# Graph attention layer, weighted source sums, feed-forward and batch-norm stages

A Trainium2 kernel in raw Bass, and a series of changes to it. Each change is traced through the code, then its result is given.

The kernel runs a graph network over 3125 nodes and 50000 edges, with edges handled as 104 batches of four 128-edge items. In `attention`, Pool gathers source rows into a ring of four `G` buffers, DVE builds `edge_node` masks, PE turns them into PSUM banks 0 and 1, and ACT copies these into `node_edge`. DVE and ACT then form the exponential edge scores, PE sums the messages per tile into banks 4 to 7, and DVE adds them into `A`. In `sum_by_source`, ACT stages `key`, PE and DVE build `same` and `weight_node`, PE forms the sums, and Pool scatters them with an accumulating DMA at the rows in `rowid`. Every engine runs its own stream, and semaphores counted per batch order them; `batches` peels the first batches and loops over the rest, while `Steps` keeps DVE's own count in `dve`.

## The inputs

The reference program's inputs, by name, type and shape:

~~~text
x: float32 [3125, 256]
src: int32 [50000]
dst: int32 [50000]
edge_weight: float32 [50000]
L0_gnn_W: float32 [256, 256]
L0_gnn_att_src: float32 [4, 64]
L0_gnn_att_dst: float32 [4, 64]
L0_gnn_bias: float32 [256]
L0_gnn_ln_gamma: float32 [256]
L0_gnn_ln_beta: float32 [256]
L0_ffn_attention_mask: float32 [8, 1, 1, 128]
L0_ffn_wr: float32 [256, 1]
L0_ffn_br: float32 [1]
L0_ffn_w1: float32 [256, 1024]
L0_ffn_b1: float32 [1024]
L0_ffn_w2: float32 [1024, 256]
L0_ffn_b2: float32 [256]
L1_gnn_eps: float32 [1]
L1_gnn_W1: float32 [256, 256]
L1_gnn_b1: float32 [256]
L1_gnn_g1: float32 [256]
L1_gnn_be1: float32 [256]
L1_gnn_W2: float32 [256, 256]
L1_gnn_b2: float32 [256]
L1_gnn_g2: float32 [256]
L1_gnn_be2: float32 [256]
L1_ffn_Wr: float32 [256, 8]
L1_ffn_br: float32 [8]
L1_ffn_W1: float32 [8, 256, 512]
L1_ffn_b1: float32 [8, 512]
L1_ffn_W2: float32 [8, 512, 256]
L1_ffn_b2: float32 [8, 256]
L1_ffn_gamma: float32 [256]
L1_ffn_beta: float32 [256]
~~~

## The kernel

This version passes the check below. Parts that the changes do not touch are left out, as marked.

~~~python
import concourse.bass as bass
from concourse import mybir
from contextlib import ExitStack
F32 = mybir.dt.float32
I32 = mybir.dt.int32
U32 = mybir.dt.uint32
ALU = mybir.AluOpType
ACT = mybir.ActivationFunctionType
AX = mybir.AxisListType
ds = bass.ds
P = 128
N = 3125
D = 256
KD = D // P
E = 50000
NT = -(-N // P)
NPAD = NT * P
TAIL = N - (NT - 1) * P
TC = 5
NC = NT // TC
CW = TC * P
HALF = CW // 2
HEADS = 4
FH = D // HEADS
HID = 1024
MH = HID // P
EXPERTS = 8
FE = 512
SLOPE = 0.2
EPS = 1e-5
KEPT = int(0.5 * N) - 1
CAPACITY = float(-(-N * 5 // (4 * EXPERTS)))
HEADROOM = 60.0
EROWS = -(-E // P)
LAST = E - (EROWS - 1) * P
GR4 = 4
FIELDS = 4
BATCH = 4
RING = 4
BODY = 2 * RING
NBATCH = 104
ITEMS = NBATCH * BATCH
ITEMPAD = ITEMS + RING * BATCH
BUCKETED = GR4 * P
CAP = 64.0
ROUND = 12582912.0
MSG = D + HEADS
SPARE = NPAD - 1
ROWS = NPAD + P
TABLES = BATCH
assert EROWS + NT - 1 <= ITEMS <= GR4 * P and ITEMPAD <= GR4 * P and NBATCH % BODY == 0 and NT == NC * TC
assert HEADROOM < CAP
FREE = 1
class Steps:
    def __init__(self, eng, sem):
        self.eng, self.sem, self.n, self.base = eng, sem, 0, None
    def value(self):
        return self.n if self.base is None else self.base + self.n
    def __call__(self, ins):
        ins.then_inc(self.sem, 1)
        self.n += 1
    def wait(self):
        self.eng.wait_ge(self.sem, self.value())
    def begin(self, i, per):
        self.before, self.per, self.base, self.n = self.n, per, i * per + self.n, 0
    def end(self, trips):
        assert self.n == self.per, (self.n, self.per)
        self.n, self.base = self.before + trips * self.per, None
def build(nc, x, src, dst, edge_weight, g0_W, g0_as, g0_ad, g0_bias, g0_gamma, g0_beta, f0_wr, f0_br,
# ... lines 70 to 72 left out
    with ctx:
        def sb(name, shape, dt=F32):
            return ctx.enter_context(nc.sbuf_tensor(name, shape, dt))
        def sem(name):
            return ctx.enter_context(nc.semaphore(name))
        htab = nc.dram_tensor("htab", [NPAD, MSG], F32).ap()
        etab = nc.dram_tensor("etab", [BUCKETED + ITEMS, P * FIELDS], F32).ap()
        ttab = nc.dram_tensor("ttab", [GR4 * P], I32).ap()
        sum1 = nc.dram_tensor("sum1", [TABLES * ROWS, D], F32).ap()
        wtab = nc.dram_tensor("wtab", [NPAD], F32).ap()
        X = sb("X", [P, NT, D])
        XN = sb("XN", [P, NT, D])
# ... lines 85 to 87 left out
        HN = R1[:, :].rearrange("p (t c) -> p t c", t=NT)
        A = R2[:, 0:NT * MSG].rearrange("p (t c) -> p t c", t=NT)
        B = R3[:, :].rearrange("p (t c) -> p t c", t=NT)
        H1 = R1[:, 0:KD * NPAD].rearrange("p (k n) -> p k n", k=KD)
        H2 = R3[:, 0:KD * NPAD].rearrange("p (k n) -> p k n", k=KD)
        Z = R2[:, 0:NT * D].rearrange("p (t c) -> p t c", t=NT)
# ... lines 94 to 156 left out
        def taker(of, limit):
            at = [0]
            def part(n):
                at[0] += n
                assert at[0] <= limit
                return of[:, at[0] - n:at[0]]
            return part
# ... lines 164 to 176 left out
        G = [part(BATCH * MSG).rearrange("p (u c) -> p u c", u=BATCH) for _ in range(RING)]
# ... lines 178 to 180 left out
        part = taker(ht, MH * CW)
        weight_node = [part(BATCH * P).rearrange("p (u n) -> p u n", u=BATCH) for _ in range(2)]
        node_src = [part(BATCH * P).rearrange("p (u e) -> p u e", u=BATCH) for _ in range(2)]
        M = [part(BATCH * D).rearrange("p (u c) -> p u c", u=BATCH) for _ in range(2)]
        xcf = xc[:, :, :].rearrange("p t c -> p (t c)")
        same = [xcf[:, j * BATCH * P:(j + 1) * BATCH * P].rearrange("p (u e) -> p u e", u=BATCH) for j in range(2)]
        earlier = xcf[:, 2 * BATCH * P:2 * BATCH * P + P]
        ez = [sb(f"ez{h}", [P, BATCH, HEADS]) for h in range(2)]
        gat = [sb(f"gat{j}", [P, BATCH], I32) for j in range(RING)]
        key = [sb(f"key{h}", [P, BATCH]) for h in range(2)]
        rowid = [sb(f"rowid{h}", [P, BATCH], I32) for h in range(2)]
        es = sb("es", [P, 3, BATCH])
        PS = ctx.enter_context(nc.psum_tensor("PS", [P, 8, 512], F32))
        PSF = PS[:, :, :].rearrange("p b c -> p (b c)")
        names = """x_in idx_clear idx_in watt_in vec_in f0w_in gw_in r1_in zero_set zeroed ones_set ident_set
            const_set iota_set dve stat var_ready std_ready norm_done xc_ready xt_read xt_ready wext_ready
            rec_ready order_max order_known flag_ready at_least_ready rows_counted item_row_ready rec_stored got_in
            dloc_ready fields_turned fields_kept tileT_done tileT_ready tiles_stored tiles_in
# ... lines 199 to 210 left out
        block = ctx.enter_context(nc.Block())
        def nodes(ap):
            return ap.rearrange("(t p) c -> p t c", p=P)
        def on_all(ap):
            return ap.rearrange("(o c) -> o c", o=1).to_broadcast([P, ap.shape[0]])
        def batches(eng, run, step=None, per=0):
            for j in range(BODY):
                run(j, j % RING, j // RING)
            with eng.Fori(1, NBATCH // BODY) as i:
                if step:
                    step.begin(i - 1, BODY * per)
                for j in range(BODY):
                    run(i * BODY + j, j % RING, i * (BODY // RING) + j // RING)
                if step:
                    step.end(NBATCH // BODY - 1)
        def after(b, n):
            return not isinstance(b, int) or b >= n
        def items(b):
            return ds(b * BATCH, BATCH)
        @block.sync
        def _(sp):
# ... lines 232 to 310 left out
        def _(pool):
# ... lines 312 to 318 left out
            pool.iota(number[:, :], pattern=[[P, GR4]], base=0, channel_multiplier=1,
                      allow_small_or_imprecise_dtypes=True).then_inc(s["iota_set"], 1)
            pool.memset(ident[:, :], 1.0).then_inc(s["ones_set"], 1)
            pool.memset(lower[:, :], 1.0).then_inc(s["ones_set"], 1)
            pool.memset(ones[:, :], 1.0).then_inc(s["const_set"], 1)
            pool.wait_ge(s["ones_set"], 2)
            pool.affine_select(out=ident[:, :], in_=ident[:, :], compare_op=ALU.is_equal, fill=0.0, base=0,
# ... lines 326 to 328 left out
            pool.iota(spare_row[:, :], pattern=[[0, 1]], base=NPAD, channel_multiplier=1,
                      allow_small_or_imprecise_dtypes=True).then_inc(s["const_set"], 1)
            pool.iota(table_of[:, :], pattern=[[ROWS, BATCH]], base=0, channel_multiplier=0,
                      allow_small_or_imprecise_dtypes=True).then_inc(s["const_set"], 1)
            pool.memset(small[:, 2:3], EPS).then_inc(s["const_set"], 1)
            pool.iota(iota[:, :], pattern=[[1, P]], base=0, channel_multiplier=0,
                      allow_small_or_imprecise_dtypes=True).then_inc(s["const_set"], 1)
            pool.wait_ge(s["order_max"], 1)
            pool.partition_all_reduce(unsorted[:, 1:2], unsorted[:, 0:1], P, bass.bass_isa.ReduceOp.max).then_inc(s["order_known"], 1)
            def chunks(stage, source, kept):
                with pool.Fori(0, NC) as i:
                    pool.wait_ge(s["xt_read"], i + (NC * stage + FREE))
                    pool.wait_ge(*kept)
                    pool.tensor_copy(xc[:, :, :], source[:, ds(i * TC, TC), :]).then_inc(s["xc_ready"], 1)
            def hold():
                pool.sem_inc(s["pool_held"], 1)
            pool.wait_ge(s["rec_stored"], 16 * 5)
            pool.wait_ge(s["flag_ready"], 1)
            flag = pool.value_load(unsortedI[0:1, 0:1])
            with pool.If(flag > 0):
                pool.wait_ge(s["place_ready"], 1)
                spots = etab.rearrange("r (e f) -> (r e) f", f=FIELDS)
                recs = rec.rearrange("p g e f -> p (g e) f")
                with pool.Fori(0, BUCKETED) as c:
                    pool.tensor_copy(put_at[:, :], placeI[:, ds(c, 1)]).then_inc(s["put_set"], 1)
                    pool.tensor_copy(put_rec[:, :].unsqueeze(1), recs[:, ds(c, 1), :]).then_inc(s["put_set"], 1)
                    pool.wait_ge(s["put_set"], c * 2 + 2)
                    hold()
                    pool.indirect_dma_start(spots, bass.IndirectOffsetOnAxis(ap=put_at[:, 0:1], axis=0),
                                            put_rec[:, :], None).then_inc(s["put_done"], 16)
                    pool.wait_ge(s["put_done"], c * 16 + 16)
            pool.wait_ge(s["item_row_ready"], 1)
            for g in range(GR4):
# ... lines 362 to 365 left out
            pool.wait_ge(s["amax_ready"], 1)
            pool.partition_all_reduce(gmax[:, :], amax[:, :], P, bass.bass_isa.ReduceOp.max).then_inc(s["gmax_ready"], 1)
            def gather(b, j, n):
                pool.wait_ge(s["staged"], b + 1)
                if after(b, RING):
                    pool.wait_ge(s["tile_summed"], (b - (RING - 1)) * BATCH)
                hold()
                for u in range(BATCH):
                    pool.indirect_dma_start(G[j][:, u, :], None, htab,
                                            bass.IndirectOffsetOnAxis(ap=gat[j][:, u:u + 1], axis=0)
                                            ).then_inc(gathered[j], 16)
            pool.wait_ge(s["h_stored"], 16)
            batches(pool, gather)
            chunks(1, XN, (s["norm_done"], 3 * NT))
            def scatter(b, j, n):
                for u in range(BATCH):
                    if after(b, 1):
                        pool.wait_ge(added[u], b * 16)
                    pool.wait_ge(s["sums_kept"], b * BATCH + (u + 1))
                    pool.wait_ge(s["row_ready"], b + 1)
                    hold()
                    pool.indirect_dma_start(sum1, bass.IndirectOffsetOnAxis(ap=rowid[j % 2][:, u:u + 1], axis=0),
                                            M[j % 2][:, u, :], None, compute_op=ALU.add).then_inc(added[u], 16)
# ... lines 389 to 393 left out
        def _(act):
            stds = [0]
            HT = ht[:, :].rearrange("p (m c) -> p m c", m=MH)
            def apart():
                act.wait_ge(s["const_set"], 6)
            def std():
                stds[0] += 1
                act.wait_ge(s["const_set"], 6)
                act.wait_ge(s["var_ready"], stds[0])
                act.activation(rstd[:, :], var[:, :], ACT.Sqrt, bias=small[:, 2:3]).then_inc(s["std_ready"], 1)
            def turned(i, stage, used, before):
                act.wait_ge(s["xt_read"], i + (NC * stage + 1 + FREE))
                act.wait_ge(s[used], before + FREE)
                act.activation(xt[:, :, :].rearrange("p k c -> p (k c)"), PSF[:, 0:KD * CW],
                               ACT.Copy).then_inc(s["xt_ready"], 1)
            for q in ("xt_ready", "h1_kept", "h2_kept"):
                act.sem_inc(s[q], FREE)
# ... lines 411 to 413 left out
            for f, to in enumerate((srcT, dloc, ewT)):
                act.wait_ge(s["fields_turned"], f + 1)
                act.activation(to[:, :], PS[:, f, 0:ITEMPAD], ACT.Copy).then_inc(s["fields_kept"], 1)
            act.preload_act_table(ACT.Exp)
            act.wait_ge(s["shift_ready"], 2)
            act.activation(exs[:, :, :], zb[:, :, :], ACT.Exp).then_inc(s["exs_ready"], 1)
            def stage_gather(b, j):
                act.wait_ge(s["fields_kept"], 3)
                act.activation(gat[j][:, :], srcT[:, items(b)], ACT.Copy).then_inc(s["staged"], 1)
            def keep_spread(b, h):
                act.wait_ge(s["turned"], b + 1)
                act.activation(node_edge[h], PS[:, h, :].rearrange("p (u e) -> p u e", u=BATCH),
                               ACT.Copy).then_inc(s["node_edge_kept"], 1)
            for j in range(RING):
                stage_gather(j, j)
            keep_spread(0, 0)
            def attention(b, j, n):
                act.wait_ge(s["ex_in"], b + 1)
                act.activation(G[j][:, :, D:MSG], ez[j % 2][:, :, :], ACT.Exp).then_inc(s["ex_out"], 1)
                stage_gather(b + RING, j)
                keep_spread(b + 1, 1 - j % 2)
            batches(act, attention)
            std()
            std()
            def ffn(stage, j, func, loaded):
                act.preload_act_table(func)
                act.wait_ge(*loaded)
                groups = 2 * MH
                with act.Fori(0, NC) as i:
                    turned(i, stage, "hid_done", i * groups + j * NC * groups)
                    for g in range(groups):
                        m, half = g // 2, g % 2
                        act.wait_ge(s["hid_done"], i * groups + (j * NC * groups + g + 1 + FREE))
                        act.activation(HT[:, m, half * HALF:(half + 1) * HALF], PS[:, 3 + g % 2, 0:HALF], func,
                                       bias=b1s[:, m:m + 1]).then_inc(s["hid_kept"], 1)
            ffn(1, 0, ACT.Gelu_apprx_tanh, (s["f0w_in"], 48))
            std()
            def stage_key(b, h):
                act.wait_ge(s["fields_kept"], 3)
                act.activation(key[h][:, :], srcT[:, items(b)], ACT.Copy).then_inc(s["key_staged"], 1)
            stage_key(0, 0)
            def sum_by_source(b, j, n):
                h = j % 2
                if after(b, 1):
                    act.wait_ge(s["row_ready"], b)
                stage_key(b + 1, 1 - h)
                act.wait_ge(s["node_src_done"], b + 1)
                act.activation(node_src[h], PS[:, 2 + h, :].rearrange("p (u e) -> p u e", u=BATCH),
                               ACT.Copy).then_inc(s["node_src_kept"], 1)
                for u in range(BATCH):
                    if after(b, 2):
                        act.wait_ge(added[u], (b - 1) * 16)
                    act.wait_ge(s["summed"], b * BATCH + (u + 1))
                    act.activation(M[h][:, u, :], PS[:, 4 + u, 0:D], ACT.Copy).then_inc(s["sums_kept"], 1)
            batches(act, sum_by_source)
            act.wait_ge(s["gw_in"], 16 * 8)
# ... lines 470 to 477 left out
            def bn_std(n):
                act.wait_ge(s["bnv_ready"], KD * n)
                act.activation(bsc[:, 0, :], bmv[:, :, 1], ACT.Sqrt, bias=small[:, 2:3]).then_inc(s["bnstd_ready"], 1)
            def bn_relu(i, n, of, ready):
                for m in range(KD):
                    act.wait_ge(s["bn_ready"], n)
                    act.activation(xt[:, m, :], of[:, m, ds(i * CW, CW)], ACT.Relu, bias=bsc[:, 2, m:m + 1],
                                   scale=bsc[:, 1, m:m + 1]).then_inc(s[ready], 1)
# ... lines 486 to 509 left out
        def _(pe):
            HT = ht[:, :].rearrange("p (m c) -> p m c", m=MH)
            def turn(i, stage):
                pe.wait_ge(s["xc_ready"], i + (NC * stage + 1))
                pe.wait_ge(s["xt_ready"], i + (NC * stage + FREE))
                for k in range(KD):
                    for u in range(TC):
                        c = k * CW + u * P
                        mm = pe.transpose(PSF[:, c:c + P], xc[:, u, k * P:(k + 1) * P], ident[:, :])
                mm.then_inc(s["xt_read"], 1)
                pe.wait_ge(s["xt_ready"], i + (NC * stage + 1 + FREE))
            for q in ("xt_read", "proj_done", "hid_done", "h1_done", "h2_done", "back_done"):
                pe.sem_inc(s[q], FREE)
            pe.wait_ge(s["const_set"], 6)
            pe.wait_ge(s["at_least_ready"], 1)
            for j in range(GR4):
                for g in range(GR4):
                    mm = pe.matmul(PS[:, 7, j:j + 1], at_least[:, g, j * P:(j + 1) * P], ones[:, 0:1],
                                   start=(g == 0), stop=(g == GR4 - 1))
            mm.then_inc(s["rows_counted"], 1)
            pe.wait_ge(s["flag_ready"], 1)
            flag = pe.value_load(unsortedI[0:1, 0:1])
            with pe.If(flag > 0):
                pe.wait_ge(s["bucket_counted"], 1)
                pe.matmul(PS[:, 6, 0:NT], ones[:, :], bk[:, 0, :], start=True, stop=True)
                pe.matmul(PS[:, 5, 0:NT], lower[:, :], bk[:, 0, :], start=True, stop=True).then_inc(s["bucket_summed"], 1)
            pe.wait_ge(s["ident_set"], 1)
            pe.wait_ge(s["wext_ready"], 4)
            with pe.Fori(0, NC) as i:
                turn(i, 0)
                pe.wait_ge(s["proj_kept"], i * TC + FREE)
                for u in range(TC):
                    for k in range(KD):
                        mm = pe.matmul(PS[:, 3 + u, 0:MSG + HEADS], xt[:, k, u * P:(u + 1) * P], wext[:, k, :],
                                       start=(k == 0), stop=(k == KD - 1))
                    mm.then_inc(s["proj_done"], 1)
            pe.wait_ge(s["proj_kept"], NT + FREE)
            pe.wait_ge(s["dloc_ready"], 1)
            for f in range(3):
                for g in range(GR4):
                    mm = pe.transpose(PS[:, f, g * P:(g + 1) * P], got[:, g, :, f], ident[:, :])
                mm.then_inc(s["fields_turned"], 1)
            pe.transpose(PS[0:GR4, 3, 0:P], item_tile[:, :], ident[:, :]).then_inc(s["tileT_done"], 1)
            tile_regs = [pe.alloc_register(f"pe_tile{u}") for u in range(BATCH)]
            def load_tiles(b):
                pe.load(tile_regs, tiles[0:1, items(b)])
                return [pe.snap(r, min_val=0, max_val=NT - 1) for r in tile_regs]
            def spread(b, j):
                h = j % 2
                pe.wait_ge(s["edge_node_ready"], b + 1)
                for u in range(BATCH):
                    mm = pe.transpose(PS[:, h, u * P:(u + 1) * P], edge_node[j][:, u, :], ident[:, :])
                mm.then_inc(s["turned"], 1)
                t = load_tiles(b)
                pe.wait_ge(s["node_edge_kept"], b + 1)
                for u in range(BATCH):
                    mm = pe.matmul(PS[:, 2 + h, u * 2 * HEADS:(u + 1) * 2 * HEADS], node_edge[h][:, u, :],
                                   qn[:, ds(t[u], 1), :], start=True, stop=True)
                mm.then_inc(s["spread"], 1)
            pe.wait_ge(s["fields_kept"], 3)
            pe.wait_ge(s["tiles_in"], 16)
            spread(0, 0)
            def attention(b, j, n):
                spread(b + 1, (j + 1) % RING)
                pe.wait_ge(s["msg_ready"], b + 1)
                for u in range(BATCH):
                    if after(b, 1):
                        pe.wait_ge(s["tile_added"], (b - 1) * BATCH + (u + 1))
                    pe.matmul(PS[:, 4 + u, 0:MSG], edge_node[j][:, u, :], G[j][:, u, :],
                              start=True, stop=True).then_inc(s["tile_summed"], 1)
            batches(pe, attention)
            pe.wait_ge(s["wlog_ready"], 1)
            pe.transpose(PS[0:NT, 7, 0:P], wl[:, :], ident[:, :]).then_inc(s["wlT_done"], 1)
            def ffn(stage, j, loaded):
                for q in loaded:
                    pe.wait_ge(*q)
                groups = 2 * MH
                with pe.Fori(0, NC) as i:
                    turn(i, stage)
                    for g in range(groups):
                        m, half = g // 2, g % 2
                        if g >= 2:
                            pe.wait_ge(s["hid_kept"], i * groups + (j * NC * groups + g - 1))
                        for k in range(KD):
                            mm = pe.matmul(PS[:, 3 + g % 2, 0:HALF], w1s[:, k, m * P:(m + 1) * P],
                                           xt[:, k, half * HALF:(half + 1) * HALF], start=(k == 0), stop=(k == KD - 1))
                        mm.then_inc(s["hid_done"], 1)
                    pe.wait_ge(s["hid_kept"], i * groups + (j * NC * groups + groups))
                    for u in range(TC):
                        pe.wait_ge(s["y_kept"], i * TC + (j * NT + max(0, u - 2) + FREE))
                        for m in range(MH):
                            mm = pe.matmul(PS[:, 5 + u % 3, 0:D], HT[:, m, u * P:(u + 1) * P], w2s[:, m, :],
                                           start=(m == 0), stop=(m == MH - 1))
                        mm.then_inc(s["y_done"], 1)
            pe.wait_ge(s["wlT_ready"], 1)
            ffn(1, 0, ((s["f0w_in"], 48),))
            def row_of(b, h):
                pe.wait_ge(s["key_staged"], b + 1)
                for u in range(BATCH):
                    mm = pe.matmul(PS[:, h, u * P:(u + 1) * P], key[h][:, u:u + 1].to_broadcast([P, P]),
                                   ident[:, :], start=True, stop=True)
                mm.then_inc(s["rowed"], 1)
            row_of(0, 0)
            def sum_by_source(b, j, n):
                h = j % 2
                if after(b, 1):
                    pe.wait_ge(s["weights_ready"], b)
                row_of(b + 1, 1 - h)
                pe.wait_ge(s["weights_ready"], b + 1)
                for u in range(BATCH):
                    mm = pe.matmul(PS[:, 2 + h, u * P:(u + 1) * P], weight_node[h][:, u, :], same[h][:, u, :],
                                   start=True, stop=True)
                mm.then_inc(s["node_src_done"], 1)
                t = load_tiles(b)
                pe.wait_ge(s["node_src_kept"], b + 1)
                for u in range(BATCH):
                    if after(b, 1):
                        pe.wait_ge(s["sums_kept"], (b - 1) * BATCH + (u + 1))
                    pe.matmul(PS[:, 4 + u, 0:D], node_src[h][:, u, :], XN[:, ds(t[u], 1), :],
                              start=True, stop=True).then_inc(s["summed"], 1)
            batches(pe, sum_by_source)
            def layer(i, j, done, kept):
                pe.wait_ge(s[kept], i * 4 + FREE)
                for g in range(4):
                    m, half = g // 2, g % 2
                    for k in range(KD):
                        mm = pe.matmul(PS[:, 3 + g, 0:HALF], gw[:, j, k, m * P:(m + 1) * P],
                                       xt[:, k, half * HALF:(half + 1) * HALF], start=(k == 0), stop=(k == KD - 1))
                    mm.then_inc(s[done], 1)
            pe.wait_ge(s["gw_in"], 16 * 8)
            with pe.Fori(0, NC) as i:
# ... lines 641 to 673 left out
        def _(v):
            step = Steps(v, s["dve"])
            norms = [0]
            def link(ins):
                step(ins)
                step.wait()
            def norm(of, to):
                n = norms[0]
                with v.Fori(0, NC) as i:
                    for u in range(TC):
                        t = i * TC + u
                        v.bn_stats(st[:, ds(t, 1), :], of(t)).then_inc(s["stat"], 1)
                v.wait_ge(s["stat"], NT * (n + 1))
                step(v.tensor_tensor(mean[:, :], st[:, :, 1], st[:, :, 4], ALU.add))
                step(v.tensor_tensor(t1[:, :], st[:, :, 1], st[:, :, 4], ALU.subtract))
                step(v.tensor_tensor(t2[:, :], st[:, :, 2], st[:, :, 5], ALU.add))
                step.wait()
                step(v.tensor_scalar(mean[:, :], mean[:, :], 0.5, None, ALU.mult))
                link(v.scalar_tensor_tensor(out=t1[:, :], in0=t1[:, :], scalar=0.25, in1=t1[:, :], op0=ALU.mult, op1=ALU.mult))
                v.scalar_tensor_tensor(out=var[:, :], in0=t2[:, :], scalar=1.0 / D, in1=t1[:, :], op0=ALU.mult,
                                       op1=ALU.add).then_inc(s["var_ready"], 1)
                v.wait_ge(s["std_ready"], n + 1)
                link(v.reciprocal(rstd[:, :], rstd[:, :]))
                with v.Fori(0, NC) as i:
                    for u in range(TC):
                        t = i * TC + u
                        v.tensor_scalar(to(t), of(t), mean[:, ds(t, 1)], rstd[:, ds(t, 1)], ALU.subtract,
                                        ALU.mult).then_inc(s["norm_done"], 1)
                norms[0] += 1
                v.wait_ge(s["norm_done"], NT * norms[0])
            def tile(a):
                return lambda t: a[:, ds(t, 1), 0:D]
            def row(j, n=NT):
                return rows[:, j:j + 1, :].to_broadcast([P, n, D])
            def add_tables(a, b):
                for u in range(1, TABLES):
                    v.wait_ge(s["sums1_in"], 16 * (u + 1))
                    v.tensor_tensor(a, a, b, ALU.add).then_inc(s["table_added"], 1)
                v.wait_ge(s["table_added"], TABLES - 1)
# ... lines 713 to 732 left out
            def whole(to, of, scale, bias):
                link(v.tensor_scalar(to, of, scale, bias, ALU.mult, ALU.add))
                link(v.tensor_scalar(to, to, ROUND, None, ALU.add))
                link(v.tensor_scalar(to, to, -ROUND, None, ALU.add))
# ... lines 737 to 753 left out
                def then(ins):
                    sort(ins)
                    sort.wait()
# ... lines 757 to 798 left out
            with v.Fori(0, NC) as i:
                for u in range(TC):
                    v.wait_ge(s["proj_done"], i * TC + (u + 1 + FREE))
                    v.tensor_scalar(HN[:, ds(i * TC + u, 1), :], PS[:, 3 + u:4 + u, 0:MSG + HEADS], 0.0, None,
                                    ALU.add).then_inc(s["proj_kept"], 1)
            v.wait_ge(s["got_in"], 16 * GR4)
            v.tensor_tensor(got[:, :, :, 1], got[:, :, :, 1], item_node[:, :].unsqueeze(2).to_broadcast([P, GR4, P]),
                            ALU.subtract).then_inc(s["dloc_ready"], 1)
            v.wait_ge(s["proj_kept"], NT + FREE)
            a_src, a_dst = HN[:, :, D:MSG], HN[:, :, MSG:MSG + HEADS]
            v.tensor_reduce(amax[:, :], a_src.rearrange("p t h -> p h t"), AX.X, ALU.max).then_inc(s["amax_ready"], 1)
            step(v.tensor_copy(qn[:, :, 0:HEADS], a_dst))
            link(v.tensor_tensor(zs[:, :, :], a_src, a_dst, ALU.add))
# ... lines 812 to 815 left out
            v.scalar_tensor_tensor(out=qn[:, :, HEADS:2 * HEADS], in0=zb[:, :, :], scalar=-HEADROOM, in1=zs[:, :, :],
                                   op0=ALU.add, op1=ALU.max).then_inc(s["shift_ready"], 1)
            v.wait_ge(s["shift_ready"], 1)
            v.tensor_tensor(zb[:, :, :], zs[:, :, :], qn[:, :, HEADS:2 * HEADS], ALU.subtract).then_inc(s["shift_ready"], 1)
            v.wait_ge(s["tileT_done"], 1)
            v.tensor_copy(tileT[:, :], PS[0:GR4, 3, 0:P]).then_inc(s["tileT_ready"], 1)
            tile_regs = [v.alloc_register(f"dve_tile{u}") for u in range(BATCH)]
            def match(b, j):
                v.tensor_tensor(edge_node[j], iota[:, :].unsqueeze(1).to_broadcast([P, BATCH, P]),
                                dloc[:, items(b)].unsqueeze(2).to_broadcast([P, BATCH, P]),
                                ALU.is_equal).then_inc(s["edge_node_ready"], 1)
            def load_tiles(b):
                v.load(tile_regs, tiles[0:1, items(b)])
                return [v.snap(r, min_val=0, max_val=NT - 1) for r in tile_regs]
            def add_to_tile(b, u, t):
                v.wait_ge(s["tile_summed"], b * BATCH + (u + 1))
                if u or after(b, 1):
                    v.wait_ge(s["tile_added"], b * BATCH + u)
                v.tensor_tensor(A[:, ds(t[u], 1), :], PS[:, 4 + u:5 + u, 0:MSG], A[:, ds(t[u], 1), :],
                                ALU.add).then_inc(s["tile_added"], 1)
            def attention(b, j, n):
                h = j % 2
                match(b + 1, (j + 1) % RING)
                v.wait_ge(gathered[j], n * (16 * BATCH) + 16 * BATCH)
                v.wait_ge(s["spread"], b + 1)
                e = ez[h][:, :, :]
                q = PS[:, 2 + h, 0:BATCH * 2 * HEADS].rearrange("p (u c) -> p u c", u=BATCH)
                t = load_tiles(b - 1) if after(b, 1) else None
                step(v.tensor_tensor(e, G[j][:, :, D:MSG], q[:, :, 0:HEADS], ALU.add))
                if t:
                    add_to_tile(b - 1, 0, t)
                step.wait()
                step(v.scalar_tensor_tensor(out=e, in0=e, scalar=SLOPE, in1=e, op0=ALU.mult, op1=ALU.max))
                if t:
                    add_to_tile(b - 1, 1, t)
                step.wait()
                step(v.tensor_tensor(e, e, q[:, :, HEADS:2 * HEADS], ALU.subtract))
                if t:
                    add_to_tile(b - 1, 2, t)
                step.wait()
                v.tensor_scalar(e, e, CAP, None, ALU.min).then_inc(s["ex_in"], 1)
                if t:
                    add_to_tile(b - 1, 3, t)
                v.wait_ge(s["ex_out"], b + 1)
                m = G[j][:, :, 0:D].rearrange("p u (h f) -> p u h f", h=HEADS)
                v.tensor_tensor(m, m, G[j][:, :, D:MSG].unsqueeze(3).to_broadcast([P, BATCH, HEADS, FH]),
                                ALU.mult).then_inc(s["msg_ready"], 1)
            v.wait_ge(s["const_set"], 6)
            v.wait_ge(s["fields_kept"], 3)
            v.wait_ge(s["tiles_in"], 16)
            v.wait_ge(s["zeroed"], 16 * TABLES)
            match(0, 0)
            batches(v, attention, step, 3)
            t = load_tiles(NBATCH - 1)
            for u in range(BATCH):
                add_to_tile(NBATCH - 1, u, t)
            v.wait_ge(s["tile_added"], ITEMS)
            heads = lambda a: a[:, :, 0:D].rearrange("p t (h f) -> p t h f", h=HEADS)
            of_head = lambda a: a.unsqueeze(3).to_broadcast([P, NT, HEADS, FH])
            v.wait_ge(s["h_stored"], 16)
            v.wait_ge(s["exs_ready"], 1)
            link(v.tensor_tensor(heads(HN), heads(HN), of_head(exs[:, :, :]), ALU.mult))
# ... lines 878 to 912 left out
            with v.Fori(0, NC) as i:
                for u in range(TC):
# ... lines 915 to 917 left out
                    v.tensor_tensor(ftmp[:, u % 2, :], PS[:, 5 + u % 3, 0:D], rows[:, B2R, :], ALU.add).then_inc(s["y_kept"], 1)
                    v.wait_ge(s["y_kept"], t + (1 + FREE))
                    v.scalar_tensor_tensor(out=X[:, ds(t, 1), :], in0=ftmp[:, u % 2:u % 2 + 1, :], scalar=wm[:, ds(t, 1)],
                                           in1=X[:, ds(t, 1), :], op0=ALU.mult, op1=ALU.add).then_inc(s["x_added"], 1)
            v.wait_ge(s["x_added"], NT + FREE)
            norm(tile(X), tile(XN))
            def sum_by_source(b, j, n):
                h = j % 2
                v.wait_ge(s["rowed"], b + 1)
                if after(b, 2):
                    v.wait_ge(s["node_src_done"], b - 1)
                step(v.tensor_tensor(same[h], PS[:, h, :].rearrange("p (u e) -> p u e", u=BATCH),
                                     key[h][:, :].unsqueeze(2).to_broadcast([P, BATCH, P]), ALU.is_equal))
                for u in range(BATCH):
                    link(v.scalar_tensor_tensor(out=earlier, in0=PS[:, h, u * P:(u + 1) * P], scalar=key[h][:, u:u + 1],
                                                in1=lower[:, :], op0=ALU.is_equal, op1=ALU.mult, accum_out=es[:, 0, u:u + 1]))
                for u in range(BATCH):
                    c = ds(b * BATCH + u, 1)
                    mm = v.tensor_scalar(weight_node[h][:, u, :], iota[:, :], dloc[:, c], ewT[:, c], ALU.is_equal, ALU.mult)
                mm.then_inc(s["weights_ready"], 1)
                step(v.tensor_scalar(es[:, 1, :], key[h][:, :], -1.0, spare_row[:, 0:1], ALU.mult, ALU.add))
                link(v.tensor_tensor(es[:, 2, :], key[h][:, :], table_of[:, :], ALU.add))
                link(v.scalar_tensor_tensor(out=es[:, 1, :], in0=es[:, 0, :], scalar=1.0, in1=es[:, 1, :], op0=ALU.min, op1=ALU.mult))
                if after(b, 2):
                    for u in range(BATCH):
                        v.wait_ge(added[u], (b - 1) * 16)
                v.tensor_tensor(rowid[h][:, :], es[:, 1, :], es[:, 2, :], ALU.add).then_inc(s["row_ready"], 1)
            batches(v, sum_by_source, step, 8)
            link(v.tensor_scalar(small[:, 3:4], small[:, 1:2], 1.0, None, ALU.add))
            add_tables(Z, R3[:, 0:NT * D].rearrange("p (t c) -> p t c", t=NT))
            v.scalar_tensor_tensor(out=Z, in0=XN[:, :, :], scalar=small[:, 3:4], in1=Z, op0=ALU.mult,
                                   op1=ALU.add).then_inc(s["a_ready"], 1)
            def batch_norm(n, of, g, be):
                for m in range(KD):
                    for j in range(7):
                        step(v.bn_stats(bst[:, m, j, :], of[:, m, j * 512:min(N, (j + 1) * 512)]))
                step.wait()
                for m in range(KD):
                    v.bn_aggr(bmv[:, m, :], bst[:, m, :, :].rearrange("p j c -> p (j c)")).then_inc(s["bnv_ready"], 1)
# ... lines 957 to 960 left out
                link(v.tensor_tensor(bsc[:, 2, :], bmv[:, :, 0], bsc[:, 1, :], ALU.mult))
                v.tensor_tensor(bsc[:, 2, :], gcol[:, be, :], bsc[:, 2, :], ALU.subtract).then_inc(s["bn_ready"], 1)
            v.wait_ge(s["gw_in"], 16 * 8)
            v.wait_ge(s["h1_kept"], 4 * NC + FREE)
# ... lines 965 to 967 left out
            with v.Fori(0, NC) as i:
                xi = X[:, ds(i * TC, TC), :]
                v.wait_ge(s["back_done"], i + (1 + FREE))
                v.tensor_tensor(xi, xi, PSF[:, 0:KD * CW].rearrange("p (t c) -> p t c", t=TC), ALU.add).then_inc(s["back_added"], 1)
            v.wait_ge(s["back_added"], NC + FREE)
            norm(tile(X), tile(XN))
# ... lines 974 to 980 left out
            def softmax(n, of, ex, to, w):
                link(v.tensor_reduce(r1[:, 0:1], rt[:, of, 0:w], AX.X, ALU.max))
                v.tensor_scalar(r1[:, 1:2], r1[:, 0:1], -1.0, None, ALU.mult).then_inc(s["rexp_in"], 1)
                v.wait_ge(s["rexp_out"], n)
                link(v.tensor_reduce(r1[:, 2:3], rt[:, ex, 0:w], AX.X, ALU.add))
                link(v.reciprocal(r1[:, 3:4], r1[:, 2:3]))
                return v.tensor_scalar(rt[:, to, 0:w], rt[:, ex, 0:w], r1[:, 3:4], None, ALU.mult)
# ... lines 988 to 1019 left out
_INS = ["x", "src", "dst", "edge_weight", "L0_gnn_W", "L0_gnn_att_src", "L0_gnn_att_dst", "L0_gnn_bias",
# ... lines 1021 to 1024 left out
def kernel(**inputs):
# ... lines 1026 to 1031 left out
    for name in _INS:
        a = _np.ascontiguousarray(inputs[name])
        arrays[f"in_{name}_dram"] = a
        args.append(nc.dram_tensor(f"in_{name}_dram", a.shape, _mybir.dt.from_np(a.dtype), kind="ExternalInput").ap())
    args.append(nc.dram_tensor("out_dram", (N, D), F32, kind="ExternalOutput").ap())
# ... lines 1037 to 1040 left out
~~~

## The check

Each version is built for the chip and then run in the instruction-level simulator with its race detector on. The run must end, and the outputs must be finite and agree with the reference within bounds. A version can fail by a data race (a PSUM bank conflict among them), a semaphore race, a deadlock, NaN or inf, wrong values, a read of memory that it has not written, or a refusal by the build. The simulator fills memory that was never written with NaN and refuses most reads of bytes that still belong to an earlier tile.

## Change 1, to the kernel above

~~~diff
--- before.py
+++ after.py
@@ -184,10 +184,10 @@
         M = [part(BATCH * D).rearrange("p (u c) -> p u c", u=BATCH) for _ in range(2)]
         xcf = xc[:, :, :].rearrange("p t c -> p (t c)")
         same = [xcf[:, j * BATCH * P:(j + 1) * BATCH * P].rearrange("p (u e) -> p u e", u=BATCH) for j in range(2)]
-        earlier = xcf[:, 2 * BATCH * P:2 * BATCH * P + P]
+        earlier = part(BATCH * P).rearrange("p (u e) -> p u e", u=BATCH)
         ez = [sb(f"ez{h}", [P, BATCH, HEADS]) for h in range(2)]
         gat = [sb(f"gat{j}", [P, BATCH], I32) for j in range(RING)]
-        key = [sb(f"key{h}", [P, BATCH]) for h in range(2)]
+        key = [sb(f"key{j}", [P, BATCH]) for j in range(RING)]
         rowid = [sb(f"rowid{h}", [P, BATCH], I32) for h in range(2)]
         es = sb("es", [P, 3, BATCH])
         PS = ctx.enter_context(nc.psum_tensor("PS", [P, 8, 512], F32))
@@ -428,10 +428,10 @@
                 stage_gather(j, j)
             keep_spread(0, 0)
             def attention(b, j, n):
+                keep_spread(b + 1, 1 - j % 2)
                 act.wait_ge(s["ex_in"], b + 1)
                 act.activation(G[j][:, :, D:MSG], ez[j % 2][:, :, :], ACT.Exp).then_inc(s["ex_out"], 1)
                 stage_gather(b + RING, j)
-                keep_spread(b + 1, 1 - j % 2)
             batches(act, attention)
             std()
             std()
@@ -448,15 +448,16 @@
                                        bias=b1s[:, m:m + 1]).then_inc(s["hid_kept"], 1)
             ffn(1, 0, ACT.Gelu_apprx_tanh, (s["f0w_in"], 48))
             std()
-            def stage_key(b, h):
+            def stage_key(b, j):
                 act.wait_ge(s["fields_kept"], 3)
-                act.activation(key[h][:, :], srcT[:, items(b)], ACT.Copy).then_inc(s["key_staged"], 1)
+                act.activation(key[j][:, :], srcT[:, items(b)], ACT.Copy).then_inc(s["key_staged"], 1)
             stage_key(0, 0)
+            stage_key(1, 1)
             def sum_by_source(b, j, n):
                 h = j % 2
-                if after(b, 1):
-                    act.wait_ge(s["row_ready"], b)
-                stage_key(b + 1, 1 - h)
+                if after(b, 2):
+                    act.wait_ge(s["row_ready"], b - 1)
+                stage_key(b + 2, (j + 2) % RING)
                 act.wait_ge(s["node_src_done"], b + 1)
                 act.activation(node_src[h], PS[:, 2 + h, :].rearrange("p (u e) -> p u e", u=BATCH),
                                ACT.Copy).then_inc(s["node_src_kept"], 1)
@@ -603,10 +604,10 @@
                         mm.then_inc(s["y_done"], 1)
             pe.wait_ge(s["wlT_ready"], 1)
             ffn(1, 0, ((s["f0w_in"], 48),))
-            def row_of(b, h):
+            def row_of(b, j):
                 pe.wait_ge(s["key_staged"], b + 1)
                 for u in range(BATCH):
-                    mm = pe.matmul(PS[:, h, u * P:(u + 1) * P], key[h][:, u:u + 1].to_broadcast([P, P]),
+                    mm = pe.matmul(PS[:, j % 2, u * P:(u + 1) * P], key[j][:, u:u + 1].to_broadcast([P, P]),
                                    ident[:, :], start=True, stop=True)
                 mm.then_inc(s["rowed"], 1)
             row_of(0, 0)
@@ -614,7 +615,7 @@
                 h = j % 2
                 if after(b, 1):
                     pe.wait_ge(s["weights_ready"], b)
-                row_of(b + 1, 1 - h)
+                row_of(b + 1, (j + 1) % RING)
                 pe.wait_ge(s["weights_ready"], b + 1)
                 for u in range(BATCH):
                     mm = pe.matmul(PS[:, 2 + h, u * P:(u + 1) * P], weight_node[h][:, u, :], same[h][:, u, :],
@@ -927,16 +928,16 @@
                 if after(b, 2):
                     v.wait_ge(s["node_src_done"], b - 1)
                 step(v.tensor_tensor(same[h], PS[:, h, :].rearrange("p (u e) -> p u e", u=BATCH),
-                                     key[h][:, :].unsqueeze(2).to_broadcast([P, BATCH, P]), ALU.is_equal))
+                                     key[j][:, :].unsqueeze(2).to_broadcast([P, BATCH, P]), ALU.is_equal))
                 for u in range(BATCH):
-                    link(v.scalar_tensor_tensor(out=earlier, in0=PS[:, h, u * P:(u + 1) * P], scalar=key[h][:, u:u + 1],
+                    step(v.scalar_tensor_tensor(out=earlier[:, u, :], in0=PS[:, h, u * P:(u + 1) * P], scalar=key[j][:, u:u + 1],
                                                 in1=lower[:, :], op0=ALU.is_equal, op1=ALU.mult, accum_out=es[:, 0, u:u + 1]))
                 for u in range(BATCH):
                     c = ds(b * BATCH + u, 1)
                     mm = v.tensor_scalar(weight_node[h][:, u, :], iota[:, :], dloc[:, c], ewT[:, c], ALU.is_equal, ALU.mult)
                 mm.then_inc(s["weights_ready"], 1)
-                step(v.tensor_scalar(es[:, 1, :], key[h][:, :], -1.0, spare_row[:, 0:1], ALU.mult, ALU.add))
-                link(v.tensor_tensor(es[:, 2, :], key[h][:, :], table_of[:, :], ALU.add))
+                step(v.tensor_scalar(es[:, 1, :], key[j][:, :], -1.0, spare_row[:, 0:1], ALU.mult, ALU.add))
+                link(v.tensor_tensor(es[:, 2, :], key[j][:, :], table_of[:, :], ALU.add))
                 link(v.scalar_tensor_tensor(out=es[:, 1, :], in0=es[:, 0, :], scalar=1.0, in1=es[:, 1, :], op0=ALU.min, op1=ALU.mult))
                 if after(b, 2):
                     for u in range(BATCH):
~~~

The change moves `keep_spread` ahead of the `ex_in` wait, stages `key` two batches ahead in four buffers, and gives `earlier` four planes written without waits between them. Two things are to be checked: whether each `key` slot is restaged only after its last readers finish, and whether `es[:, 1, :]` and `es[:, 2, :]` are rewritten only after the previous batch's `rowid` add has read them.

ACT's batch b fills `key` slot (b + 2) % 4, last used by batch b - 2, after `act.wait_ge(s["row_ready"], b - 1)`. That count means batch b - 2's `rowid` add has finished. DVE's reads of the slot precede that add, and DVE opened that batch by waiting `rowed >= b - 1`, raised by PE's reads. Slots 2 and 3 are fresh for b = 0 and 1. The `key` slots hold.

`es` still has one copy. Batch 0 ends with the add into `rowid[0]`, which reads `es[:, 1, :]` and `es[:, 2, :]` and raises only `row_ready`. Batch 1 waits `rowed >= 2`, which PE raises in `row_of(1, 1)` after `key_staged >= 2`, and both stagings come before the batches. The four `scalar_tensor_tensor` are now `step`, not `link`, so DVE waits on no count of its own before `step(v.tensor_scalar(es[:, 1, :], key[j][:, :], -1.0`.

That write to `es[:, 1, :]` has no wait covering the add's read; the write to `es[:, 2, :]` repeats the fault one instruction later. The Trainium skill's PSUM page calls VectorE's queue strict FIFO, and nine instructions stand between, so the simulator's rule is broken, while a chip's data is likely unharmed.

Verdict: it fails with a data race.

Result: the version failed with a data race.

~~~text
RaceCondition: Single-core race (core 0)
WRITE(es) without proper synchronization with prior op READ(es) which is DVE instruction #1489, but this WRITE is only synchronized with DVE instructions through #1488.
Prior Instruction I-7133 : DVE TensorTensor wait:S[dve]>=457 out=[dt.int32@rowid0_set:[[4, 128], [1, 4]]] in=[dt.float32@es_set+4:[[12, 128], [1, 4]], dt.float32@es_set+8:[[12, 128], [1, 4]]] op=AluOpType.add  update:S[row_ready]++1
Current Instruction I-7144 : DVE TensorScalarPtr out=[dt.float32@es_set+4:[[12, 128], [1, 4]]] in=[dt.float32@key1_set:[[4, 128], [1, 4]], -1, dt.float32@spare_row_set:[[1, 128], [1, 1]]] op0=AluOpType.mult reverse0=False op1=AluOpType.add reverse1=False apply_transpose=False is_tensor_scalar_addr=False is_scalar_tensor_tensor=False is_tensor_tensor_scan=False negate_second_output=False  update:S[dve]++1
~~~

## Change 2, to the kernel above

~~~diff
--- before.py
+++ after.py
@@ -184,12 +184,12 @@
         M = [part(BATCH * D).rearrange("p (u c) -> p u c", u=BATCH) for _ in range(2)]
         xcf = xc[:, :, :].rearrange("p t c -> p (t c)")
         same = [xcf[:, j * BATCH * P:(j + 1) * BATCH * P].rearrange("p (u e) -> p u e", u=BATCH) for j in range(2)]
-        earlier = xcf[:, 2 * BATCH * P:2 * BATCH * P + P]
+        earlier = part(BATCH * P).rearrange("p (u e) -> p u e", u=BATCH)
         ez = [sb(f"ez{h}", [P, BATCH, HEADS]) for h in range(2)]
         gat = [sb(f"gat{j}", [P, BATCH], I32) for j in range(RING)]
-        key = [sb(f"key{h}", [P, BATCH]) for h in range(2)]
+        key = [sb(f"key{j}", [P, BATCH]) for j in range(RING)]
         rowid = [sb(f"rowid{h}", [P, BATCH], I32) for h in range(2)]
-        es = sb("es", [P, 3, BATCH])
+        es = sb("es", [P, 2, 3, BATCH])
         PS = ctx.enter_context(nc.psum_tensor("PS", [P, 8, 512], F32))
         PSF = PS[:, :, :].rearrange("p b c -> p (b c)")
         names = """x_in idx_clear idx_in watt_in vec_in f0w_in gw_in r1_in zero_set zeroed ones_set ident_set
@@ -428,10 +428,10 @@
                 stage_gather(j, j)
             keep_spread(0, 0)
             def attention(b, j, n):
+                keep_spread(b + 1, 1 - j % 2)
                 act.wait_ge(s["ex_in"], b + 1)
                 act.activation(G[j][:, :, D:MSG], ez[j % 2][:, :, :], ACT.Exp).then_inc(s["ex_out"], 1)
                 stage_gather(b + RING, j)
-                keep_spread(b + 1, 1 - j % 2)
             batches(act, attention)
             std()
             std()
@@ -448,15 +448,16 @@
                                        bias=b1s[:, m:m + 1]).then_inc(s["hid_kept"], 1)
             ffn(1, 0, ACT.Gelu_apprx_tanh, (s["f0w_in"], 48))
             std()
-            def stage_key(b, h):
+            def stage_key(b, j):
                 act.wait_ge(s["fields_kept"], 3)
-                act.activation(key[h][:, :], srcT[:, items(b)], ACT.Copy).then_inc(s["key_staged"], 1)
+                act.activation(key[j][:, :], srcT[:, items(b)], ACT.Copy).then_inc(s["key_staged"], 1)
             stage_key(0, 0)
+            stage_key(1, 1)
             def sum_by_source(b, j, n):
                 h = j % 2
-                if after(b, 1):
-                    act.wait_ge(s["row_ready"], b)
-                stage_key(b + 1, 1 - h)
+                if after(b, 2):
+                    act.wait_ge(s["row_ready"], b - 1)
+                stage_key(b + 2, (j + 2) % RING)
                 act.wait_ge(s["node_src_done"], b + 1)
                 act.activation(node_src[h], PS[:, 2 + h, :].rearrange("p (u e) -> p u e", u=BATCH),
                                ACT.Copy).then_inc(s["node_src_kept"], 1)
@@ -603,10 +604,10 @@
                         mm.then_inc(s["y_done"], 1)
             pe.wait_ge(s["wlT_ready"], 1)
             ffn(1, 0, ((s["f0w_in"], 48),))
-            def row_of(b, h):
+            def row_of(b, j):
                 pe.wait_ge(s["key_staged"], b + 1)
                 for u in range(BATCH):
-                    mm = pe.matmul(PS[:, h, u * P:(u + 1) * P], key[h][:, u:u + 1].to_broadcast([P, P]),
+                    mm = pe.matmul(PS[:, j % 2, u * P:(u + 1) * P], key[j][:, u:u + 1].to_broadcast([P, P]),
                                    ident[:, :], start=True, stop=True)
                 mm.then_inc(s["rowed"], 1)
             row_of(0, 0)
@@ -614,7 +615,7 @@
                 h = j % 2
                 if after(b, 1):
                     pe.wait_ge(s["weights_ready"], b)
-                row_of(b + 1, 1 - h)
+                row_of(b + 1, (j + 1) % RING)
                 pe.wait_ge(s["weights_ready"], b + 1)
                 for u in range(BATCH):
                     mm = pe.matmul(PS[:, 2 + h, u * P:(u + 1) * P], weight_node[h][:, u, :], same[h][:, u, :],
@@ -926,22 +927,23 @@
                 v.wait_ge(s["rowed"], b + 1)
                 if after(b, 2):
                     v.wait_ge(s["node_src_done"], b - 1)
+                    v.wait_ge(s["row_ready"], b - 1)
                 step(v.tensor_tensor(same[h], PS[:, h, :].rearrange("p (u e) -> p u e", u=BATCH),
-                                     key[h][:, :].unsqueeze(2).to_broadcast([P, BATCH, P]), ALU.is_equal))
+                                     key[j][:, :].unsqueeze(2).to_broadcast([P, BATCH, P]), ALU.is_equal))
                 for u in range(BATCH):
-                    link(v.scalar_tensor_tensor(out=earlier, in0=PS[:, h, u * P:(u + 1) * P], scalar=key[h][:, u:u + 1],
-                                                in1=lower[:, :], op0=ALU.is_equal, op1=ALU.mult, accum_out=es[:, 0, u:u + 1]))
+                    step(v.scalar_tensor_tensor(out=earlier[:, u, :], in0=PS[:, h, u * P:(u + 1) * P], scalar=key[j][:, u:u + 1],
+                                                in1=lower[:, :], op0=ALU.is_equal, op1=ALU.mult, accum_out=es[:, h, 0, u:u + 1]))
                 for u in range(BATCH):
                     c = ds(b * BATCH + u, 1)
                     mm = v.tensor_scalar(weight_node[h][:, u, :], iota[:, :], dloc[:, c], ewT[:, c], ALU.is_equal, ALU.mult)
                 mm.then_inc(s["weights_ready"], 1)
-                step(v.tensor_scalar(es[:, 1, :], key[h][:, :], -1.0, spare_row[:, 0:1], ALU.mult, ALU.add))
-                link(v.tensor_tensor(es[:, 2, :], key[h][:, :], table_of[:, :], ALU.add))
-                link(v.scalar_tensor_tensor(out=es[:, 1, :], in0=es[:, 0, :], scalar=1.0, in1=es[:, 1, :], op0=ALU.min, op1=ALU.mult))
+                step(v.tensor_scalar(es[:, h, 1, :], key[j][:, :], -1.0, spare_row[:, 0:1], ALU.mult, ALU.add))
+                link(v.tensor_tensor(es[:, h, 2, :], key[j][:, :], table_of[:, :], ALU.add))
+                link(v.scalar_tensor_tensor(out=es[:, h, 1, :], in0=es[:, h, 0, :], scalar=1.0, in1=es[:, h, 1, :], op0=ALU.min, op1=ALU.mult))
                 if after(b, 2):
                     for u in range(BATCH):
                         v.wait_ge(added[u], (b - 1) * 16)
-                v.tensor_tensor(rowid[h][:, :], es[:, 1, :], es[:, 2, :], ALU.add).then_inc(s["row_ready"], 1)
+                v.tensor_tensor(rowid[h][:, :], es[:, h, 1, :], es[:, h, 2, :], ALU.add).then_inc(s["row_ready"], 1)
             batches(v, sum_by_source, step, 8)
             link(v.tensor_scalar(small[:, 3:4], small[:, 1:2], 1.0, None, ALU.add))
             add_tables(Z, R3[:, 0:NT * D].rearrange("p (t c) -> p t c", t=NT))
~~~

The change stages `key` two batches ahead in four buffers, splits `earlier` into four planes, doubles `es` with a `row_ready` wait, and moves `keep_spread` earlier. Two things are to be checked: whether the `row_ready` wait at `b - 1` covers the last read of the `es` half being rewritten, and whether ACT restages a `key` slot only after PE and DVE have finished with it.

`es[:, h]` is rewritten in batch b after batch b - 2 used it. Its last read is the add into `rowid[h]`, which raises `row_ready` once per batch, so a count of b - 1 means batch b - 2's add is done. DVE waits for it before the first write; halves 0 and 1 are fresh in batches 0 and 1. The `min` that reads `es[:, h, 0, :]` follows a `link` whose count includes all four accumulating steps. The halves hold.

ACT's batch b fills `key` slot (b + 2) % 4 after `row_ready >= b - 1`. That add follows every DVE read of batch b - 2's slot, and DVE had waited `rowed >= b - 1`, raised after PE's reads. Slots 0 to 3 are first filled unshared, and `key_staged` reaches b + 1 at `stage_key` of batch b. The slots hold.

`earlier` brings the `ht` pieces to 1024 + 1024 + 2048 + 512 = 4608 of 5120. The early `keep_spread(b + 1)` waits for `match(b + 1)`, DVE's first line in batch b, and PE's transposes, issued after `spread(b - 1)` read that `node_edge`; DVE and PE enter batch b on what ACT raised by the end of its batch b - 1.

Verdict: it passes the check.

Result: the version passed the check.

## Change 3, to the kernel above

This one passes the check and is taken as given; a later change starts from it.

~~~diff
--- before.py
+++ after.py
@@ -214,15 +214,15 @@
         def on_all(ap):
             return ap.rearrange("(o c) -> o c", o=1).to_broadcast([P, ap.shape[0]])
         def batches(eng, run, step=None, per=0):
-            for j in range(BODY):
-                run(j, j % RING, j // RING)
-            with eng.Fori(1, NBATCH // BODY) as i:
+            for j in range(RING):
+                run(j, j, 0)
+            with eng.Fori(1, NBATCH // RING) as i:
                 if step:
-                    step.begin(i - 1, BODY * per)
-                for j in range(BODY):
-                    run(i * BODY + j, j % RING, i * (BODY // RING) + j // RING)
+                    step.begin(i - 1, RING * per)
+                for j in range(RING):
+                    run(i * RING + j, j, i)
                 if step:
-                    step.end(NBATCH // BODY - 1)
+                    step.end(NBATCH // RING - 1)
         def after(b, n):
             return not isinstance(b, int) or b >= n
         def items(b):
@@ -349,7 +349,9 @@
                 pool.wait_ge(s["place_ready"], 1)
                 spots = etab.rearrange("r (e f) -> (r e) f", f=FIELDS)
                 recs = rec.rearrange("p g e f -> p (g e) f")
+                pool.sem_inc(s["put_done"], 16)
                 with pool.Fori(0, BUCKETED) as c:
+                    pool.wait_ge(s["put_done"], c * 16 + 16)
                     pool.tensor_copy(put_at[:, :], placeI[:, ds(c, 1)]).then_inc(s["put_set"], 1)
                     pool.tensor_copy(put_rec[:, :].unsqueeze(1), recs[:, ds(c, 1), :]).then_inc(s["put_set"], 1)
                     pool.wait_ge(s["put_set"], c * 2 + 2)
@@ -428,10 +430,10 @@
                 stage_gather(j, j)
             keep_spread(0, 0)
             def attention(b, j, n):
+                keep_spread(b + 1, 1 - j % 2)
                 act.wait_ge(s["ex_in"], b + 1)
                 act.activation(G[j][:, :, D:MSG], ez[j % 2][:, :, :], ACT.Exp).then_inc(s["ex_out"], 1)
                 stage_gather(b + RING, j)
-                keep_spread(b + 1, 1 - j % 2)
             batches(act, attention)
             std()
             std()
~~~

## Change 4, on top of change 2

~~~diff
--- before.py
+++ after.py
@@ -448,16 +448,15 @@
                                        bias=b1s[:, m:m + 1]).then_inc(s["hid_kept"], 1)
             ffn(1, 0, ACT.Gelu_apprx_tanh, (s["f0w_in"], 48))
             std()
-            def stage_key(b, j):
+            def stage_key(b, h):
                 act.wait_ge(s["fields_kept"], 3)
-                act.activation(key[j][:, :], srcT[:, items(b)], ACT.Copy).then_inc(s["key_staged"], 1)
+                act.activation(key[h][:, :], srcT[:, items(b)], ACT.Copy).then_inc(s["key_staged"], 1)
             stage_key(0, 0)
-            stage_key(1, 1)
-            def sum_by_source(b, j, n):
+            def sum_by_source(b, j, i):
                 h = j % 2
-                if after(b, 2):
-                    act.wait_ge(s["row_ready"], b - 1)
-                stage_key(b + 2, (j + 2) % RING)
+                if after(b, 1):
+                    act.wait_ge(s["row_ready"], b)
+                stage_key(b + 1, 1 - h)
                 act.wait_ge(s["node_src_done"], b + 1)
                 act.activation(node_src[h], PS[:, 2 + h, :].rearrange("p (u e) -> p u e", u=BATCH),
                                ACT.Copy).then_inc(s["node_src_kept"], 1)
@@ -522,18 +521,18 @@
             for q in ("xt_read", "proj_done", "hid_done", "h1_done", "h2_done", "back_done"):
                 pe.sem_inc(s[q], FREE)
             pe.wait_ge(s["const_set"], 6)
+            pe.wait_ge(s["flag_ready"], 1)
+            flag = pe.value_load(unsortedI[0:1, 0:1])
+            with pe.If(flag > 0):
+                pe.wait_ge(s["bucket_counted"], 1)
+                pe.matmul(PS[:, 6, 0:NT], ones[:, :], bk[:, 0, :], start=True, stop=True)
+                pe.matmul(PS[:, 5, 0:NT], lower[:, :], bk[:, 0, :], start=True, stop=True).then_inc(s["bucket_summed"], 1)
             pe.wait_ge(s["at_least_ready"], 1)
             for j in range(GR4):
                 for g in range(GR4):
                     mm = pe.matmul(PS[:, 7, j:j + 1], at_least[:, g, j * P:(j + 1) * P], ones[:, 0:1],
                                    start=(g == 0), stop=(g == GR4 - 1))
             mm.then_inc(s["rows_counted"], 1)
-            pe.wait_ge(s["flag_ready"], 1)
-            flag = pe.value_load(unsortedI[0:1, 0:1])
-            with pe.If(flag > 0):
-                pe.wait_ge(s["bucket_counted"], 1)
-                pe.matmul(PS[:, 6, 0:NT], ones[:, :], bk[:, 0, :], start=True, stop=True)
-                pe.matmul(PS[:, 5, 0:NT], lower[:, :], bk[:, 0, :], start=True, stop=True).then_inc(s["bucket_summed"], 1)
             pe.wait_ge(s["ident_set"], 1)
             pe.wait_ge(s["wext_ready"], 4)
             with pe.Fori(0, NC) as i:
~~~

The change returns ACT's `stage_key` to one batch ahead with a two-way index, and moves PE's flag-guarded bucket matmuls ahead of the `rows_counted` matmuls. Two things are to be checked: whether the new PE order leaves no wait cycle among `bucket_counted`, `at_least_ready` and `rows_counted`, and whether the `key` buffer that ACT fills for each batch is the one PE and DVE read.

PE's moved block waits `flag_ready`, and under `flag > 0` also `bucket_counted`; it writes PSUM banks 6 and 5. The `rows_counted` matmuls wait `at_least_ready` and write bank 7. PE raises `bucket_summed` and `rows_counted` and waits for neither; the move alters which group is issued first, which under `flag > 0` puts the `rows_counted` matmuls behind the wait for `bucket_counted`, and no PSUM bank is shared. The printed lines show no wait on `rows_counted` ahead of `flag_ready` or `bucket_counted`, though the lines that raise these are left out. The `key` buffers decide.

ACT calls `stage_key(0, 0)`, then in batch 0 `stage_key(1, 1)`, and in batch 1, where h = 1, `stage_key(2, 0)`. Its index is `1 - h`, so it writes `key[0]` and `key[1]` in turn.

PE and DVE keep the four-way index of the version it starts from. PE's batch 0 runs `row_of(1, 1)`, which reads a filled buffer. PE's batch 1 runs `row_of(b + 1, (j + 1) % RING)`, that is `row_of(2, 2)`. Its wait, `key_staged >= 3`, is met by the staging of batch 2, but those values lie in `key[0]`. The matmul then takes `key[2][:, u:u + 1]`, which ACT's index never reaches. PE reads memory the kernel has not written, and `row_of(3, 3)` would do the same with `key[3]`.

Verdict: it reads memory that it has not written, or goes out of bounds.

Result: the version read memory that it had not written, or went out of bounds.

~~~text
RuntimeError: Attempt to read data for sbuf tensor key2 (id: 82) accessed memory that's uninitialized
~~~

## Change 5, on top of change 3

~~~diff
--- before.py
+++ after.py
@@ -48,7 +48,7 @@
 SPARE = NPAD - 1
 ROWS = NPAD + P
 TABLES = BATCH
-assert EROWS + NT - 1 <= ITEMS <= GR4 * P and ITEMPAD <= GR4 * P and NBATCH % BODY == 0 and NT == NC * TC
+assert EROWS + NT - 1 <= ITEMS <= GR4 * P and ITEMPAD <= GR4 * P and NBATCH % RING == 0 and NT == NC * TC
 assert HEADROOM < CAP
 FREE = 1
 class Steps:
@@ -349,9 +349,7 @@
                 pool.wait_ge(s["place_ready"], 1)
                 spots = etab.rearrange("r (e f) -> (r e) f", f=FIELDS)
                 recs = rec.rearrange("p g e f -> p (g e) f")
-                pool.sem_inc(s["put_done"], 16)
                 with pool.Fori(0, BUCKETED) as c:
-                    pool.wait_ge(s["put_done"], c * 16 + 16)
                     pool.tensor_copy(put_at[:, :], placeI[:, ds(c, 1)]).then_inc(s["put_set"], 1)
                     pool.tensor_copy(put_rec[:, :].unsqueeze(1), recs[:, ds(c, 1), :]).then_inc(s["put_set"], 1)
                     pool.wait_ge(s["put_set"], c * 2 + 2)
@@ -430,10 +428,10 @@
                 stage_gather(j, j)
             keep_spread(0, 0)
             def attention(b, j, n):
-                keep_spread(b + 1, 1 - j % 2)
                 act.wait_ge(s["ex_in"], b + 1)
                 act.activation(G[j][:, :, D:MSG], ez[j % 2][:, :, :], ACT.Exp).then_inc(s["ex_out"], 1)
                 stage_gather(b + RING, j)
+                keep_spread(b + 1, 1 - j % 2)
             batches(act, attention)
             std()
             std()
~~~

The change relaxes the assertion to `NBATCH % RING`, removes the `put_done` head start and loop-top wait, and returns `keep_spread` to the end of ACT's `attention`. Two things are to be checked: whether the remaining `put_done` wait covers each scatter before `put_at` and `put_rec` are rewritten, and whether the `after` guards and `Steps` counts hold in `batches` with `RING` batches peeled.

Trip c copies into `put_at` and `put_rec`, issues one scatter worth 16, and ends with `pool.wait_ge(s["put_done"], c * 16 + 16)`. Without the head start that equals the full sum of c + 1 scatters, with one in flight at a time; the Trainium skill's DMA page says the full 16 means all data landed. Scatter c is therefore over before trip c + 1 rewrites its operands, and trip 511 waits 8192 = 512 * 16. The wait holds.

`batches` peels batches 0 to 3 and makes 25 trips of four, 4 + 100 = 104, and 104 % 4 = 0. The largest guard, `after(b, RING)`, first applies at batch 4, the loop's first. `Steps` counts 12 + 25 * 12 = 312 = 104 * 3 in `attention` and 32 + 25 * 32 = 832 = 104 * 8 in `sum_by_source`. `gathered[j]` is awaited at i * 64 + 64, its use number i + 1.

`keep_spread(b + 1)` follows `ex_in >= b + 1`, whose chain needs `spread(b)`, fed by ACT's batch b - 1, so no circle closes.

Verdict: it passes the check.

Result: the version passed the check.
